# A change to a kernel

A Trainium2 kernel in Tile. Each change is traced through the code before it is run; then its result is given, and at the end why.

## The inputs

From the reference program:

~~~python
kernel_name = 'mk_xattn_seq_d1_seqx_r2_da25b8'
~~~

The reference program's inputs, by name, type and shape:

~~~text
x: float32 [4, 2048, 512]
ctx_1024: float32 [4, 77, 512]
mask_BxSxS2_bk1: bool [4, 2048, 77]
L0_xattn_wq: float32 [512, 512]
L0_xattn_wk: float32 [512, 512]
L0_xattn_wv: float32 [512, 512]
L0_xattn_wo: float32 [512, 512]
L0_xattn_gamma: float32 [512]
L0_xattn_beta: float32 [512]
~~~

## The kernel

This version passes the check below.

~~~python
import contextlib
from contextlib import ExitStack
import concourse.bass as bass
import concourse.tile as tile
from concourse import mybir
from concourse._compat import with_exitstack
F32 = mybir.dt.float32
F32R = mybir.dt.float32r
BF16 = mybir.dt.bfloat16
U8 = mybir.dt.uint8
AF = mybir.ActivationFunctionType
ALU = mybir.AluOpType
AX = mybir.AxisListType
PSUM = bass.MemoryType.PSUM
P = 128
D = 512
H = 16
HD = 32
NK = 77
TAIL_K = 19
NK2 = NK + TAIL_K
NP = H // 2
PW = 160
GH = 4
NG = H // GH
HEADS = [GH * g + j for j in range(GH) for g in range(NG)]
NC_D = D // P
BLK = 256
MASKED = -3.0e38
EPS = 1.0e-5
WARM = 10
NPB = 3
TAILV = 8
LONE = 4
KSCALE = 1.0 / HD**0.5
@with_exitstack
def xattn_layernorm(
    ctx: ExitStack,
    tc: tile.TileContext,
    x: bass.AP,
    xT: bass.AP,
    ctxT: bass.AP,
    mask: bass.AP,
    wq: bass.AP,
    wk: bass.AP,
    wv: bass.AP,
    wo: bass.AP,
    gamma: bass.AP,
    beta: bass.AP,
    out: bass.AP,
):
    nc = tc.nc
    NB = mask.shape[0]
    TPB = mask.shape[2]
    NT = NB * TPB
    NBLK = NT // 2
    ctx.enter_context(tc.manual_schedule())
    const = ctx.enter_context(tc.tile_pool(name="const", bufs=1))
    sb = ctx.enter_context(tc.tile_pool(name="sb", bufs=2))
    ps = ctx.enter_context(tc.tile_pool(name="ps", bufs=8, space=PSUM))
    def bank(name):
        return ps.tile([P, 512], F32, tag="mm", name=name)
    const.tile([P, 96], F32, name="pad")
    wqh = const.tile([P, NC_D, D], F32R, name="wqh")
    wql = const.tile([P, NC_D, D], F32R, name="wql")
    woh = const.tile([P, NC_D, D], F32R, name="woh")
    wol = const.tile([P, NC_D, D], F32R, name="wol")
    kct = const.tile([P, NG, NB, NK2], F32, name="kct")
    vsb = const.tile([NK2, NB, D], F32, name="vsb")
    gam = const.tile([P, D], F32, name="gam")
    bet = const.tile([P, D], F32, name="bet")
    small = const.tile([P, 128], F32, name="small")
    mhalf, mneg, gates = small[:, 0:2], small[:, 2:4], small[:, 4:5]
    pbuf = [const.tile([P, NP, PW], F32, name=f"pbuf{i}") for i in range(NPB)]
    vm = small[:NK2, 64:128].rearrange("p (a r) -> p a r", a=2)
    stage_a = sb.tile([P, 2, NC_D, D], F32, tag="PT", name="stage_a")
    stage_b = sb.tile([P, 2, NC_D, D], F32, tag="PT", name="stage_b")
    ctx_f = sb.tile([P, NC_D, NB, NK2], F32, tag="B", name="ctx_f")
    ctx_h = sb.tile([P, NC_D, NB, NK2], F32R, tag="B", name="ctx_h")
    wvh = [sb.tile([P, D], F32R, tag="o", bufs=6, name=f"wvh{c}") for c in range(NC_D)]
    wv2 = [sb.tile([P, 2, D], F32R, tag=t, name=f"wvl{t}") for t in ("AH", "AL")]
    wvl = [wv2[c // 2][:, c % 2] for c in range(NC_D)]
    ctx_2 = [sb.tile([P, 2, NB, NK2], F32R, tag=t, name=f"ctx_l{t}") for t in ("AH", "AL")]
    ctx_s = [[ctx_h[:, c], ctx_2[c // 2][:, c % 2]] for c in range(NC_D)]
    def wview(w, c):
        return w[c * P : (c + 1) * P, :]
    def split(hi, lo, src):
        nc.scalar.copy(hi, src)
        nc.vector.tensor_tensor(lo, src, hi.bitcast(F32), ALU.subtract)
    def keys_of(h):
        return slice(TAIL_K, NK2) if h % 2 == 0 else slice(0, NK)
    blk, qd, qp, bat, pts = {}, {}, {}, {}, {}
    scs, nmax, sums, bts, at, pas = {}, {}, {}, {}, {}, {}
    xr, od, pos, mvs, rns, vd, ris, oe = {}, {}, {}, {}, {}, {}, {}, {}
    def load_xT(b):
        f = sb.tile([P, NC_D, BLK], F32, tag="xtf", name=f"xtf_{b}")
        nc.sync.dma_start(f, xT[b])
        blk[b] = [None, f]
    def cast_xT(b):
        h = sb.tile([P, NC_D, BLK], F32R, tag="xth", bufs=3, name=f"xth_{b}")
        nc.scalar.copy(h, blk[b][1])
        blk[b][0] = h
    def split_xT(b):
        h, f = blk[b]
        l = sb.tile([P, NC_D, BLK], F32R, tag="xtl", name=f"xtl_{b}")
        eng = nc.vector if b == 1 else nc.gpsimd
        eng.tensor_tensor(l, f, h.bitcast(F32), ALU.subtract)
        blk[b] = [h, l]
    def q_half(b, half):
        h, l = blk[b]
        if half == 0:
            qd[b] = sb.tile([P, NG, BLK], F32, tag="q", name=f"q_{b}")
        pq = bank(f"pq_{b}_{half}")
        for i in range(2):
            m = 2 * half + i
            ms = slice(m * P, (m + 1) * P)
            n = 0
            for c in range(NC_D):
                for w, r in ((wqh, h), (wqh, l), (wql, h)):
                    nc.tensor.matmul(
                        pq[:, i * BLK : (i + 1) * BLK], w[:, c, ms], r[:, c, :], start=(n == 0), stop=(n == 11)
                    )
                    n += 1
        qp[b, half] = pq
    def q_evac(b, half):
        pv = qp.pop((b, half)).rearrange("p (m r) -> p m r", m=2)
        nc.vector.tensor_copy(qd[b][:, 2 * half : 2 * half + 2, :], pv)
    def keys_part(pks, m, cs):
        for c in cs:
            n = 0
            for w, i in ((woh, 0), (woh, 1), (wol, 0)):
                nc.tensor.matmul(
                    pks[m][:, : NB * (NK + 1)],
                    w[:, c, m * P : (m + 1) * P],
                    ctx_s[c][i][:, :, : NK + 1],
                    start=(c == 0 and n == 0),
                    stop=(c == NC_D - 1 and n == 2),
                )
                n += 1
    def keys_evac(pks, m):
        for i, eng in ((m, nc.scalar), (m + 1, nc.vector)):
            pk = pks[i][:, : NB * (NK + 1)].rearrange("p (b k) -> p b k", b=NB)[:, :, :NK]
            for dst, src in ((kct[:, i, :, TAIL_K:], pk), (kct[:, i, :, :TAIL_K], pk[:, :, NK - TAIL_K :])):
                if eng is nc.scalar:
                    eng.activation(dst, src, AF.Copy, scale=KSCALE)
                else:
                    eng.tensor_scalar(dst, src, KSCALE, None, ALU.mult)
    def value_rows():
        vi = sb.tile([NK2, 2, 32], F32, tag="o", bufs=6, name="vi")
        for q0 in range(0, NK2, 32):
            for a, (z0, z1) in enumerate(((NK, NK2), (NK - TAIL_K, NK))):
                nc.vector.memset(vi[q0 : q0 + 32, a], 1.0)
                lo, hi = max(z0, q0), min(z1, q0 + 32)
                if lo < hi:
                    nc.vector.memset(vi[q0 : q0 + 32, a, lo - q0 : hi - q0], 0.0)
        nc.vector.transpose(vm, vi)
    def values(b):
        pv = bank(f"pv_{b}")
        n = 0
        for c in range(NC_D):
            for i, v in ((0, wvh), (0, wvl), (1, wvh)):
                nc.tensor.matmul(pv[:NK2, :], ctx_s[c][i][:, b, :], v[c], start=(n == 0), stop=(n == 11))
                n += 1
        vd[b] = pv
    def values_evac(b):
        pv = vd.pop(b)[:NK2].rearrange("p (q a d) -> p q a d", a=2, d=HD)
        for a in range(2):
            nc.vector.tensor_scalar(
                vsb[:, b].rearrange("p (q a d) -> p q a d", a=2, d=HD)[:, :, a], pv[:, :, a], vm[:, a, 0:1], None, ALU.mult
            )
    def load_wv():
        for c in range(NC_D):
            nc.sync.dma_start(stage_b[:, 0, c], wview(wv, c))
            nc.gpsimd.dma_start(wvh[c], wview(wv, c))
    def gate(src):
        nc.gpsimd.tensor_copy(gates, src)
    def split_wv():
        for c in range(NC_D):
            nc.vector.tensor_tensor(wvl[c], stage_b[:, 0, c], wvh[c].bitcast(F32), ALU.subtract)
    def load_wo():
        for c in range(NC_D):
            nc.sync.dma_start(stage_b[:, 1, c], wview(wo, c))
        nc.gpsimd.dma_start(woh, wo.rearrange("(c p) e -> p c e", p=P))
        nc.sync.dma_start(gam, gamma.to_broadcast((P, D)))
        nc.sync.dma_start(bet, beta.to_broadcast((P, D)))
    def split_wo(c):
        nc.vector.tensor_tensor(wol[:, c], stage_b[:, 1, c], woh[:, c].bitcast(F32), ALU.subtract)
    def load_mask(b):
        m8 = sb.tile([P, TPB, NK], U8, tag="m8", bufs=1, name=f"m8_{b}")
        nc.sync.dma_start(m8, mask[b])
        mb = sb.tile([P, TPB, NK2], BF16, tag="mb", name=f"mb_{b}")
        nz = sb.tile([P, TPB], F32, tag="nz", name=f"nz_{b}")
        bat[b] = (mb, nz, m8)
    def mask_bias(b, ts=slice(0, TPB)):
        mb, nz, m8 = bat[b]
        nc.vector.tensor_scalar(mb[:, ts, TAIL_K:], m8[:, ts], MASKED, None, ALU.mult)
        nc.vector.tensor_copy(mb[:, ts, :TAIL_K], mb[:, ts, NK:])
    def mask_nan(b):
        mb, nz, m8 = bat[b]
        nc.vector.tensor_reduce(nz, m8, AX.X, ALU.min)
        nc.vector.tensor_scalar(nz, nz, 3.0e38, 10.0, ALU.mult, ALU.mult)
        nc.vector.tensor_scalar(nz, nz, 0.0, EPS, ALU.mult, ALU.add)
    def scores(t):
        b = t // 2
        qs = qd[b]
        rs = slice((t % 2) * P, (t % 2) * P + P)
        nmax[t] = sb.tile([P, H], F32, tag="nm", bufs=3, name=f"nm_{t}")
        sums[t] = sb.tile([P, H], F32, tag="sum", bufs=3, name=f"sum_{t}")
        sc = scs[t] = [bank(f"sc_{t}_{j}") for j in range(GH)]
        for g in range(NG):
            for j in range(GH):
                q = slice(HD * j, HD * (j + 1))
                nc.tensor.matmul(
                    sc[j][:, g * NK : (g + 1) * NK],
                    qs[q, g, rs],
                    kct[q, g, t // TPB, keys_of(j)],
                    start=True,
                    stop=True,
                )
    def maxima(t, lo, hi):
        pb = pbuf[t % NPB]
        mb = bat[t // TPB][0]
        nm = nmax[t]
        for h in HEADS[lo:hi]:
            g, j = divmod(h, GH)
            nc.vector.tensor_tensor_reduce(
                pb[:, h // 2, (h % 2) * NK : (h % 2 + 1) * NK],
                scs[t][j][:, g * NK : (g + 1) * NK],
                mb[:, t % TPB, keys_of(h)],
                -1.0,
                3.0e38,
                ALU.add,
                ALU.min,
                accum_out=nm[:, h : h + 1],
            )
    def exps(t, lo, hi):
        pb = pbuf[t % NPB]
        for h in HEADS[lo:hi]:
            nc.scalar.activation(
                pb[:, h // 2, (h % 2) * NK : (h % 2 + 1) * NK],
                pb[:, h // 2, (h % 2) * NK : (h % 2 + 1) * NK],
                AF.Exp,
                bias=nmax[t][:, h : h + 1],
                scale=-1.0,
                accum_out=sums[t][:, h : h + 1],
            )
    def recip(t):
        ris[t] = sb.tile([P, H], F32, tag="ri", bufs=3, name=f"ri_{t}")
        nc.vector.reciprocal(ris[t], sums[t])
    def normalise(t):
        pv = pbuf[t % NPB][:, :, : 2 * NK].rearrange("p q (a k) -> p q a k", a=2)
        rv = ris[t].rearrange("p (q a) -> p q a", a=2)[:, :, :, None]
        nc.gpsimd.tensor_tensor(pv, pv, rv.to_broadcast((P, NP, 2, NK)), ALU.mult)
    def half_view(ap, r):
        return ap.rearrange("p (g r a) -> p g r a", r=2, a=2)[:, :, r]
    def recip_half(t, r):
        if r == 0:
            ris[t] = sb.tile([P, H], F32, tag="ri", bufs=3, name=f"ri_{t}")
        nc.vector.reciprocal(half_view(ris[t], r), half_view(sums[t], r))
    def normalise_half(t, r):
        pv = pbuf[t % NPB].rearrange("p (g r) w -> p g r w", r=2)[:, :, r, : 2 * NK]
        pv = pv.rearrange("p g (a k) -> p g a k", a=2)
        rv = half_view(ris[t], r)[:, :, :, None]
        nc.gpsimd.tensor_tensor(pv, pv, rv.to_broadcast((P, NG, 2, NK)), ALU.mult)
    def transp(t):
        b, tt = divmod(t, 2)
        if tt == 0:
            bts[b] = sb.tile([P, 5, NP, 2, 32], F32, tag="B", name=f"B_{b}")
        nc.vector.transpose(
            bts[b][:, :, :, tt, :].rearrange("p c q r -> p q c r"),
            pbuf[t % NPB].rearrange("p q (c r) -> p q c r", c=5),
        )
    def regroup(b, queues=(nc.sync,)):
        pts[b] = sb.tile([P, 4, 2, NP * 2 * 32], F32, tag="PT", name=f"PT_{b}")
        pt = pts[b]
        bt = bts[b].rearrange("p c q t r -> p c (q t r)")
        n = 0
        for c in range(3):
            src = bt[:, 2:3].to_broadcast((P, 2, NP * 2 * 32)) if c == 2 else bt[:, c : c + 4 : 3]
            for i in range(4):
                queues[n % len(queues)].dma_start(pt[32 * c : 32 * c + 32, i], src[32 * i : 32 * i + 32])
                n += 1
    def av(b):
        pt = pts[b].rearrange("p i a (q t r) -> p i a q t r", q=NP, t=2)
        for i in range(2):
            pas[b, i] = bank(f"pa_{b}_{i}")
        for g in range(NG):
            for j in range(GH):
                h = g * GH + j
                nc.tensor.matmul(
                    pas[b, g // 2][HD * j : HD * (j + 1), (g % 2) * BLK : (g % 2 + 1) * BLK],
                    vsb[:, 2 * b // TPB, HD * h : HD * (h + 1)],
                    pt[:NK2, :, h % 2, h // 2].rearrange("p i t r -> p t i r"),
                    start=True,
                    stop=True,
                )
    def av_hi(b, i):
        if i == 0:
            at[b] = [sb.tile([P, NG, BLK], F32R, tag=t, name=f"{t}_{b}") for t in ("AH", "AL")]
        nc.scalar.copy(at[b][0][:, 2 * i : 2 * i + 2], pas[b, i].rearrange("p (m r) -> p m r", m=2))
    def av_lo(b, i):
        hv = at[b][0][:, 2 * i : 2 * i + 2]
        pv = pas[b, i].rearrange("p (m r) -> p m r", m=2)
        nc.vector.tensor_tensor(at[b][1][:, 2 * i : 2 * i + 2], pv, hv.bitcast(F32), ALU.subtract)
    def av_evac(b):
        for i in range(2):
            av_hi(b, i)
            av_lo(b, i)
    def load_x(t):
        xr[t] = sb.tile([P, D], F32, tag="xr", bufs=4, name=f"xr_{t}")
        nc.sync.dma_start(xr[t], x[t * P : (t + 1) * P, :])
    def o_proj(t):
        b, tt = divmod(t, 2)
        rs = slice(tt * P, tt * P + P)
        ah, al = at[b]
        pos[t] = bank(f"po_{t}")
        for c in range(NC_D):
            for n, (a, w) in enumerate(((ah, woh), (ah, wol), (al, woh))):
                nc.tensor.matmul(
                    pos[t],
                    a[:, c, rs],
                    w[:, c, :],
                    start=(c == 0 and n == 0),
                    stop=(c == NC_D - 1 and n == 2),
                )
    def residual(t):
        b, tt = divmod(t, 2)
        if t >= NT - LONE - 2:
            if tt == 0:
                oe[b] = sb.tile([P, 2, D], F32, tag="xtl", name=f"o_{t}") if b < NBLK - 1 else sb.tile(
                    [P, 2, D], F32, tag="xth", bufs=3, name=f"o_{t}"
                )
            o = od[t] = oe[b][:, tt]
        else:
            o = od[t] = sb.tile([P, D], F32, tag="o", bufs=6, name=f"o_{t}")
        nc.vector.tensor_tensor(o, pos.pop(t), xr.pop(t), ALU.add)
    def moments(t):
        b, tt = divmod(t, 2)
        st = sb.tile([P, 6], F32, tag="st", bufs=3, name=f"st_{t}")
        nc.vector.bn_stats(st, od[t])
        if tt == 0:
            mvs[b] = sb.tile([P, 2, 2], F32, tag="mv", bufs=3, name=f"mv_{b}")
            rns[b] = sb.tile([P, 2, 2], F32, tag="rn", bufs=3, name=f"rn_{b}")
        mv, rn = mvs[b], rns[b]
        nc.vector.bn_aggr(mv[:, tt, :], st)
        nz = bat[t // TPB][1]
        lone = t >= NT - LONE
        if lone or tt == 1:
            j = slice(tt, tt + 1) if lone else slice(0, 2)
            k = (t - tt) % TPB
            nc.gpsimd.tensor_tensor(rn[:, 0, j], mv[:, j, 1], nz[:, k + j.start : k + j.stop], ALU.add)
            nc.gpsimd.tensor_tensor(rn[:, 0, j], rn[:, 0, j], mhalf[:, j], ALU.pow)
            if t < NT - TAILV:
                nc.gpsimd.tensor_tensor(rn[:, 1, :], mv[:, :, 0], rn[:, 0, :], ALU.mult)
                nc.gpsimd.tensor_tensor(rn[:, 1, :], rn[:, 1, :], mneg, ALU.mult)
    def stats(t):
        residual(t)
        moments(t)
    def scale(t):
        o = od[t]
        b, tt = divmod(t, 2)
        mv, rn = mvs[b], rns[b]
        if t >= NT - TAILV:
            nc.vector.scalar_tensor_tensor(o, o, mv[:, tt, 0:1], gam, ALU.subtract, ALU.mult)
            nc.vector.scalar_tensor_tensor(o, o, rn[:, 0, tt : tt + 1], bet, ALU.mult, ALU.add)
        else:
            nc.scalar.activation(o, o, AF.Identity, bias=rn[:, 1, tt : tt + 1], scale=rn[:, 0, tt : tt + 1])
    def affine(t):
        o = od[t]
        nc.gpsimd.tensor_tensor(o, o, gam, ALU.mult)
        nc.gpsimd.tensor_tensor(o, o, bet, ALU.add)
    def store(t):
        nc.sync.dma_start(out[t * P : (t + 1) * P, :], od.pop(t))
    nc.gpsimd.memset(mhalf, -0.5)
    nc.gpsimd.memset(mneg, -1.0)
    for pb in pbuf:
        nc.gpsimd.memset(pb[:, :, 2 * NK :], 0.0)
    warm = const.tile([P, D], BF16, name="warm")
    nc.vector.memset(warm, 0.0)
    pw = bank("pw")
    for i in range(WARM):
        nc.tensor.matmul(pw, warm[:, :P], warm, start=True, stop=True)
    x0f = sb.tile([P, NC_D, BLK], F32, tag="xtf", name="xtf_0")
    x0h = sb.tile([P, NC_D, BLK], F32R, tag="xth", bufs=3, name="xth_0")
    x0l = sb.tile([P, NC_D, BLK], F32R, tag="xtl", name="xtl_0")
    blk[0] = [x0h, x0l]
    qd[0] = sb.tile([P, NG, BLK], F32, tag="q", name="q_0")
    for c in range(NC_D):
        nc.sync.dma_start(x0f[:, c], xT[0, :, c])
        nc.sync.dma_start(stage_a[:, 0, c], wview(wq, c))
    for c in range(0, NC_D, 2):
        nc.sync.dma_start(ctx_f[:, c : c + 2], ctxT[:, c : c + 2])
    for c in range(NC_D):
        nc.sync.dma_start(stage_a[:, 1, c], wview(wk, c))
    load_mask(0)
    load_xT(1)
    value_rows()
    pq0 = [bank(f"pq_0_{m}") for m in range(NG)]
    for c in range(NC_D):
        split(x0h[:, c], x0l[:, c], x0f[:, c])
        split(wqh[:, c], wql[:, c], stage_a[:, 0, c])
        for m in range(NG):
            for n, (w, r) in enumerate(((wqh, x0h), (wqh, x0l), (wql, x0h))):
                nc.tensor.matmul(
                    pq0[m][:, :BLK],
                    w[:, c, m * P : (m + 1) * P],
                    r[:, c, :],
                    start=(c == 0 and n == 0),
                    stop=(c == NC_D - 1 and n == 2),
                )
    for c in range(NC_D):
        split(ctx_s[c][0], ctx_s[c][1], ctx_f[:, c])
        split(woh[:, c], wol[:, c], stage_a[:, 1, c])
    for m in range(0, NG, 2):
        nc.scalar.copy(qd[0][:, m], pq0[m][:, :BLK])
        nc.vector.tensor_copy(qd[0][:, m + 1], pq0[m + 1][:, :BLK])
    pks = [bank(f"pk_{m}") for m in range(NG)]
    for m in range(NG):
        keys_part(pks, m, (0, 1))
    for m in range(NG):
        keys_part(pks, m, (2, 3))
    cast_xT(1)
    split_xT(1)
    q_half(1, 0)
    mask_bias(0, slice(0, 1))
    gate(stage_a[:, 1, NC_D - 1, D - 1 :])
    load_wv()
    for m in range(0, NG, 2):
        keys_evac(pks, m)
    load_xT(2)
    for u in range(0, NT - 3, 2):
        n = u // 2
        m, k = divmod(u, TPB)
        if 3 <= n + 3 < NBLK:
            load_xT(n + 3)
        for t in (u - 4, u - 3):
            if t >= 0:
                load_x(t)
        scores(u)
        maxima(u, 0, H // 2)
        q_evac(n + 1, 0)
        maxima(u, H // 2, H)
        if n + 2 < NBLK:
            cast_xT(n + 2)
        exps(u, 0, 3 * H // 4)
        for v in list(vd):
            values_evac(v)
        if n + 2 < NBLK:
            split_xT(n + 2)
        if u == 0:
            mask_bias(0, slice(1, TPB))
            split_wv()
        if u >= 6:
            o_proj(u - 6)
        for v in {2: (1,)}.get(u, ()):
            values(v)
        q_half(n + 1, 1)
        if u >= 6:
            residual(u - 6)
            moments(u - 6)
        if u:
            transp(u - 1)
            regroup(n - 1)
        if u >= 8:
            scale(u - 8)
            scale(u - 7)
        exps(u, 3 * H // 4, H)
        if u >= 8:
            affine(u - 8)
        q_evac(n + 1, 1)
        if u == 0:
            load_wo()
        if u == 2:
            split_wo(0)
            split_wo(1)
        if k == TPB - 6 and m + 1 < NB:
            load_mask(m + 1)
        if k == TPB - 4 and m + 1 < NB:
            mask_bias(m + 1)
        if k == TPB - 2 and m + 1 < NB:
            mask_nan(m + 1)
        if u + 1 == NT - 3:
            break
        scores(u + 1)
        maxima(u + 1, 0, 3 * H // 4)
        recip(u)
        maxima(u + 1, 3 * H // 4, H)
        exps(u + 1, 0, H // 4)
        normalise(u)
        if u >= 8:
            affine(u - 7)
        for v in list(vd):
            values_evac(v)
        if u >= 4:
            av(n - 2)
            av_hi(n - 2, 0)
            av_hi(n - 2, 1)
        exps(u + 1, H // 4, H)
        if u >= 5:
            o_proj(u - 5)
        if u >= 4:
            av_lo(n - 2, 0)
        if u >= 5:
            residual(u - 5)
        if u >= 4:
            av_lo(n - 2, 1)
        transp(u)
        for v in {0: (0,), 2: (2, 3)}.get(u, ()):
            values(v)
        q_half(n + 2, 0)
        if u >= 5:
            moments(u - 5)
        if u == 0:
            mask_nan(0)
        if u == 2:
            split_wo(2)
            split_wo(3)
        recip(u + 1)
        normalise(u + 1)
        if u >= 8:
            store(u - 8)
            store(u - 7)
    A, L = NT - 3, NBLK - 1
    scores(A)
    maxima(A, 0, H)
    recip(A - 1)
    normalise(A - 1)
    affine(A - 8)
    av(L - 3)
    av_hi(L - 3, 0)
    av_hi(L - 3, 1)
    exps(A, 0, H)
    o_proj(A - 6)
    av_lo(L - 3, 0)
    av_lo(L - 3, 1)
    residual(A - 6)
    scores(A + 1)
    maxima(A + 1, 0, H)
    recip(A)
    transp(A - 1)
    normalise(A)
    exps(A + 1, 0, H)
    moments(A - 6)
    store(A - 9)
    store(A - 8)
    o_proj(A - 5)
    transp(A)
    regroup(L - 1, (nc.sync, nc.sync, nc.gpsimd))
    scores(A + 2)
    maxima(A + 2, 0, H)
    av(L - 2)
    av_hi(L - 2, 0)
    av_hi(L - 2, 1)
    recip(A + 1)
    normalise(A + 1)
    av_lo(L - 2, 0)
    av_lo(L - 2, 1)
    residual(A - 5)
    moments(A - 5)
    load_x(A - 3)
    exps(A + 2, 0, H)
    o_proj(A - 4)
    recip_half(A + 2, 0)
    normalise_half(A + 2, 0)
    residual(A - 4)
    transp(A + 1)
    load_x(A - 2)
    recip_half(A + 2, 1)
    normalise_half(A + 2, 1)
    scale(A - 7)
    scale(A - 6)
    o_proj(A - 3)
    av(L - 1)
    av_hi(L - 1, 0)
    av_hi(L - 1, 1)
    transp(A + 2)
    regroup(L, (nc.sync, nc.scalar, nc.gpsimd))
    av_lo(L - 1, 0)
    av_lo(L - 1, 1)
    moments(A - 4)
    affine(A - 7)
    residual(A - 3)
    load_x(A - 1)
    moments(A - 3)
    o_proj(A - 2)
    residual(A - 2)
    load_x(A)
    moments(A - 2)
    affine(A - 6)
    store(A - 7)
    store(A - 6)
    o_proj(A - 1)
    av(L)
    av_evac(L)
    residual(A - 1)
    load_x(A + 1)
    moments(A - 1)
    o_proj(A)
    scale(A - 5)
    store(A - 5)
    residual(A)
    load_x(A + 2)
    moments(A)
    scale(A - 4)
    store(A - 4)
    o_proj(A + 1)
    residual(A + 1)
    moments(A + 1)
    scale(A - 3)
    scale(A - 2)
    store(A - 3)
    store(A - 2)
    scale(A - 1)
    store(A - 1)
    o_proj(A + 2)
    residual(A + 2)
    moments(A + 2)
    for f in (A, A + 1, A + 2):
        scale(f)
        store(f)
def kernel(
    x,
    ctx_1024,
    mask_BxSxS2_bk1,
    L0_xattn_wq,
    L0_xattn_wk,
    L0_xattn_wv,
    L0_xattn_wo,
    L0_xattn_gamma,
    L0_xattn_beta,
):
    import numpy as np
    import concourse.bacc as bacc
    from concourse.bass_utils import run_bass_kernel_spmd
    x = np.asarray(x)
    c = np.asarray(ctx_1024)
    mk = np.asarray(mask_BxSxS2_bk1)
    B, S, Dm = x.shape
    NKc = c.shape[1]
    N = B * S
    xf = np.ascontiguousarray(x.reshape(N, Dm))
    arrays = {
        "x": xf,
        "xT": np.ascontiguousarray(xf.reshape(N // BLK, BLK, Dm // P, P).transpose(0, 3, 2, 1)),
        "ctxT": np.ascontiguousarray(
            np.concatenate([c, c[:, NK - TAIL_K :]], 1).reshape(B, NK2, Dm // P, P).transpose(3, 2, 0, 1)
        ),
        "mask": np.ascontiguousarray(mk.reshape(B, S // P, P, NKc).transpose(0, 2, 1, 3)),
        "wq": np.ascontiguousarray(L0_xattn_wq),
        "wk": np.ascontiguousarray(L0_xattn_wk),
        "wv": np.ascontiguousarray(L0_xattn_wv),
        "wo": np.ascontiguousarray(L0_xattn_wo),
        "gamma": np.ascontiguousarray(L0_xattn_gamma).reshape(1, Dm),
        "beta": np.ascontiguousarray(L0_xattn_beta).reshape(1, Dm),
    }
    nc = bacc.Bacc("TRN2", target_bir_lowering=False, num_devices=1)
    args = [
        nc.dram_tensor(n, a.shape, mybir.dt.from_np(a.dtype), kind="ExternalInput").ap() for n, a in arrays.items()
    ]
    o = nc.dram_tensor("out", (N, Dm), F32, kind="ExternalOutput").ap()
    with tile.TileContext(nc, schedule_with_timeline_sim=True) as tc:
        xattn_layernorm(tc, *args, o)
    r = run_bass_kernel_spmd(nc, [arrays], core_ids=[0])
    return r.results[0]["out"].reshape(B, S, Dm)
~~~

## The check

Each version is built for the chip and then run in the instruction-level simulator with its race detector on. The run must end, and the outputs must be finite and agree with the reference within bounds. A version can fail by a data race, a semaphore race, a deadlock, NaN or inf, wrong values, a read of memory that it has not written, or a refusal by the build. The simulator fills memory that was never written with NaN and refuses most reads of bytes that still belong to an earlier tile. Tile gives a tile its slot at its first write; tiles of one tag take their slots in the order in which the code first writes them, while other ready work may be reordered; a deadlock over slots is found when the kernel is built.

## Change 1, to the kernel above

~~~diff
--- before.py
+++ after.py
@@ -26,6 +26,7 @@
 HEADS = [GH * g + j for j in range(GH) for g in range(NG)]
 NC_D = D // P
 BLK = 256
+GRP = 2 * BLK
 MASKED = -3.0e38
 EPS = 1.0e-5
 WARM = 10
@@ -77,7 +78,7 @@
     stage_b = sb.tile([P, 2, NC_D, D], F32, tag="PT", name="stage_b")
     ctx_f = sb.tile([P, NC_D, NB, NK2], F32, tag="B", name="ctx_f")
     ctx_h = sb.tile([P, NC_D, NB, NK2], F32R, tag="B", name="ctx_h")
-    wvh = [sb.tile([P, D], F32R, tag="o", bufs=6, name=f"wvh{c}") for c in range(NC_D)]
+    wvh = [sb.tile([P, D], F32R, tag="o", bufs=8, name=f"wvh{c}") for c in range(NC_D)]
     wv2 = [sb.tile([P, 2, D], F32R, tag=t, name=f"wvl{t}") for t in ("AH", "AL")]
     wvl = [wv2[c // 2][:, c % 2] for c in range(NC_D)]
     ctx_2 = [sb.tile([P, 2, NB, NK2], F32R, tag=t, name=f"ctx_l{t}") for t in ("AH", "AL")]
@@ -89,42 +90,41 @@
         nc.vector.tensor_tensor(lo, src, hi.bitcast(F32), ALU.subtract)
     def keys_of(h):
         return slice(TAIL_K, NK2) if h % 2 == 0 else slice(0, NK)
-    blk, qd, qp, bat, pts = {}, {}, {}, {}, {}
+    fx, gx, qd, qp, bat, pts = {}, {}, {}, {}, {}, {}
     scs, nmax, sums, bts, at, pas = {}, {}, {}, {}, {}, {}
-    xr, od, pos, mvs, rns, vd, ris, oe = {}, {}, {}, {}, {}, {}, {}, {}
-    def load_xT(b):
-        f = sb.tile([P, NC_D, BLK], F32, tag="xtf", name=f"xtf_{b}")
-        nc.sync.dma_start(f, xT[b])
-        blk[b] = [None, f]
-    def cast_xT(b):
-        h = sb.tile([P, NC_D, BLK], F32R, tag="xth", bufs=3, name=f"xth_{b}")
-        nc.scalar.copy(h, blk[b][1])
-        blk[b][0] = h
-    def split_xT(b):
-        h, f = blk[b]
-        l = sb.tile([P, NC_D, BLK], F32R, tag="xtl", name=f"xtl_{b}")
-        eng = nc.vector if b == 1 else nc.gpsimd
-        eng.tensor_tensor(l, f, h.bitcast(F32), ALU.subtract)
-        blk[b] = [h, l]
-    def q_half(b, half):
-        h, l = blk[b]
-        if half == 0:
-            qd[b] = sb.tile([P, NG, BLK], F32, tag="q", name=f"q_{b}")
-        pq = bank(f"pq_{b}_{half}")
-        for i in range(2):
-            m = 2 * half + i
-            ms = slice(m * P, (m + 1) * P)
-            n = 0
-            for c in range(NC_D):
-                for w, r in ((wqh, h), (wqh, l), (wql, h)):
-                    nc.tensor.matmul(
-                        pq[:, i * BLK : (i + 1) * BLK], w[:, c, ms], r[:, c, :], start=(n == 0), stop=(n == 11)
-                    )
-                    n += 1
-        qp[b, half] = pq
-    def q_evac(b, half):
-        pv = qp.pop((b, half)).rearrange("p (m r) -> p m r", m=2)
-        nc.vector.tensor_copy(qd[b][:, 2 * half : 2 * half + 2, :], pv)
+    od, pos, mvs, rns, vd, ris = {}, {}, {}, {}, {}, {}
+    def load_xT(g, c):
+        fx[g, c] = sb.tile([P, 2, GRP], F32, tag="xtf", name=f"xtf_{g}_{c}")
+        nc.sync.dma_start(fx[g, c], xT[g, :, c : c + 2])
+    def cast_xT(g, c):
+        if c == 0:
+            gx[g] = [sb.tile([P, NC_D, GRP], F32R, tag=t, name=f"{t}_{g}") for t in ("xth", "xtl")]
+        nc.scalar.copy(gx[g][0][:, c : c + 2], fx[g, c])
+    def split_xT(g, c):
+        h, l = (a[:, c : c + 2] for a in gx[g])
+        nc.gpsimd.tensor_tensor(l, fx.pop((g, c)), h.bitcast(F32), ALU.subtract)
+    def q_rows(pq, m, g, rs):
+        h, l = gx[g]
+        n = 0
+        for c in range(NC_D):
+            for w, r in ((wqh, h), (wqh, l), (wql, h)):
+                nc.tensor.matmul(pq, w[:, c, m * P : (m + 1) * P], r[:, c, rs], start=(n == 0), stop=(n == 11))
+                n += 1
+    def q_visit(g, m):
+        if g and m == 0:
+            qd[g] = sb.tile([P, NG, GRP], F32, tag="q", name=f"q_{g}")
+        pq = qp[g, m] = bank(f"pq_{g}_{m}")
+        if g:
+            q_rows(pq, m, g, slice(0, GRP))
+        else:
+            for i in range(2):
+                q_rows(pq[:, i * BLK : (i + 1) * BLK], m + i, 0, slice(BLK, GRP))
+    def q_evac(g, m):
+        pq = qp.pop((g, m))
+        if g:
+            nc.vector.tensor_copy(qd[g][:, m, :], pq)
+        else:
+            nc.vector.tensor_copy(qd[0][:, m : m + 2, BLK:], pq.rearrange("p (m r) -> p m r", m=2))
     def keys_part(pks, m, cs):
         for c in cs:
             n = 0
@@ -146,7 +146,7 @@
                 else:
                     eng.tensor_scalar(dst, src, KSCALE, None, ALU.mult)
     def value_rows():
-        vi = sb.tile([NK2, 2, 32], F32, tag="o", bufs=6, name="vi")
+        vi = sb.tile([NK2, 2, 32], F32, tag="o", bufs=8, name="vi")
         for q0 in range(0, NK2, 32):
             for a, (z0, z1) in enumerate(((NK, NK2), (NK - TAIL_K, NK))):
                 nc.vector.memset(vi[q0 : q0 + 32, a], 1.0)
@@ -201,9 +201,8 @@
         nc.vector.tensor_scalar(nz, nz, 3.0e38, 10.0, ALU.mult, ALU.mult)
         nc.vector.tensor_scalar(nz, nz, 0.0, EPS, ALU.mult, ALU.add)
     def scores(t):
-        b = t // 2
-        qs = qd[b]
-        rs = slice((t % 2) * P, (t % 2) * P + P)
+        qs = qd[t // 4]
+        rs = slice((t % 4) * P, (t % 4) * P + P)
         nmax[t] = sb.tile([P, H], F32, tag="nm", bufs=3, name=f"nm_{t}")
         sums[t] = sb.tile([P, H], F32, tag="sum", bufs=3, name=f"sum_{t}")
         sc = scs[t] = [bank(f"sc_{t}_{j}") for j in range(GH)]
@@ -307,8 +306,8 @@
             av_hi(b, i)
             av_lo(b, i)
     def load_x(t):
-        xr[t] = sb.tile([P, D], F32, tag="xr", bufs=4, name=f"xr_{t}")
-        nc.sync.dma_start(xr[t], x[t * P : (t + 1) * P, :])
+        od[t] = sb.tile([P, D], F32, tag="o", bufs=8, name=f"o_{t}")
+        nc.sync.dma_start(od[t], x[t * P : (t + 1) * P, :])
     def o_proj(t):
         b, tt = divmod(t, 2)
         rs = slice(tt * P, tt * P + P)
@@ -324,16 +323,7 @@
                     stop=(c == NC_D - 1 and n == 2),
                 )
     def residual(t):
-        b, tt = divmod(t, 2)
-        if t >= NT - LONE - 2:
-            if tt == 0:
-                oe[b] = sb.tile([P, 2, D], F32, tag="xtl", name=f"o_{t}") if b < NBLK - 1 else sb.tile(
-                    [P, 2, D], F32, tag="xth", bufs=3, name=f"o_{t}"
-                )
-            o = od[t] = oe[b][:, tt]
-        else:
-            o = od[t] = sb.tile([P, D], F32, tag="o", bufs=6, name=f"o_{t}")
-        nc.vector.tensor_tensor(o, pos.pop(t), xr.pop(t), ALU.add)
+        nc.vector.tensor_tensor(od[t], pos.pop(t), od[t], ALU.add)
     def moments(t):
         b, tt = divmod(t, 2)
         st = sb.tile([P, 6], F32, tag="st", bufs=3, name=f"st_{t}")
@@ -380,24 +370,25 @@
     pw = bank("pw")
     for i in range(WARM):
         nc.tensor.matmul(pw, warm[:, :P], warm, start=True, stop=True)
-    x0f = sb.tile([P, NC_D, BLK], F32, tag="xtf", name="xtf_0")
-    x0h = sb.tile([P, NC_D, BLK], F32R, tag="xth", bufs=3, name="xth_0")
-    x0l = sb.tile([P, NC_D, BLK], F32R, tag="xtl", name="xtl_0")
-    blk[0] = [x0h, x0l]
-    qd[0] = sb.tile([P, NG, BLK], F32, tag="q", name="q_0")
+    for c in range(0, NC_D, 2):
+        fx[0, c] = sb.tile([P, 2, GRP], F32, tag="xtf", name=f"xtf_0_{c}")
+    gx[0] = [sb.tile([P, NC_D, GRP], F32R, tag=t, name=f"{t}_0") for t in ("xth", "xtl")]
+    qd[0] = sb.tile([P, NG, GRP], F32, tag="q", name="q_0")
+    x0h, x0l = (a[:, :, :BLK] for a in gx[0])
     for c in range(NC_D):
-        nc.sync.dma_start(x0f[:, c], xT[0, :, c])
+        nc.sync.dma_start(fx[0, c // 2 * 2][:, c % 2, :BLK], xT[0, :, c, :BLK])
         nc.sync.dma_start(stage_a[:, 0, c], wview(wq, c))
     for c in range(0, NC_D, 2):
         nc.sync.dma_start(ctx_f[:, c : c + 2], ctxT[:, c : c + 2])
     for c in range(NC_D):
         nc.sync.dma_start(stage_a[:, 1, c], wview(wk, c))
     load_mask(0)
-    load_xT(1)
+    for c in range(0, NC_D, 2):
+        nc.sync.dma_start(fx[0, c][:, :, BLK:], xT[0, :, c : c + 2, BLK:])
     value_rows()
     pq0 = [bank(f"pq_0_{m}") for m in range(NG)]
     for c in range(NC_D):
-        split(x0h[:, c], x0l[:, c], x0f[:, c])
+        split(x0h[:, c], x0l[:, c], fx[0, c // 2 * 2][:, c % 2, :BLK])
         split(wqh[:, c], wql[:, c], stage_a[:, 0, c])
         for m in range(NG):
             for n, (w, r) in enumerate(((wqh, x0h), (wqh, x0l), (wql, x0h))):
@@ -412,49 +403,64 @@
         split(ctx_s[c][0], ctx_s[c][1], ctx_f[:, c])
         split(woh[:, c], wol[:, c], stage_a[:, 1, c])
     for m in range(0, NG, 2):
-        nc.scalar.copy(qd[0][:, m], pq0[m][:, :BLK])
-        nc.vector.tensor_copy(qd[0][:, m + 1], pq0[m + 1][:, :BLK])
+        nc.scalar.copy(qd[0][:, m, :BLK], pq0[m][:, :BLK])
+        nc.vector.tensor_copy(qd[0][:, m + 1, :BLK], pq0[m + 1][:, :BLK])
     pks = [bank(f"pk_{m}") for m in range(NG)]
     for m in range(NG):
         keys_part(pks, m, (0, 1))
     for m in range(NG):
         keys_part(pks, m, (2, 3))
-    cast_xT(1)
-    split_xT(1)
-    q_half(1, 0)
+    for c in range(0, NC_D, 2):
+        split(*(a[:, c : c + 2, BLK:] for a in gx[0]), fx[0, c][:, :, BLK:])
+    q_visit(0, 0)
     mask_bias(0, slice(0, 1))
     gate(stage_a[:, 1, NC_D - 1, D - 1 :])
     load_wv()
     for m in range(0, NG, 2):
         keys_evac(pks, m)
-    load_xT(2)
+    for c in range(0, NC_D, 2):
+        fx[1, c] = stage_a[:, 0, c : c + 2]
+        nc.sync.dma_start(fx[1, c], xT[1, :, c : c + 2])
+    for c in range(0, NC_D, 2):
+        load_xT(2, c)
+    NGRP = NT // 4
+    early = {0: [(0, 2)], 1: [(1, 0), (1, 1)], 2: [(1, 2), (1, 3)]}
+    casts = {0: [(1, 0), (1, 2)], 2: [(2, 0), (2, 2)]}
+    def visits(u):
+        return early.get(u) or [divmod(u + 5, 4)] * (u + 5 < 4 * NGRP)
+    def pieces(u):
+        return casts.get(u) or [((u + 8) // 4, u % 4)] * (u + 8 < 4 * NGRP)
+    evac = [(0, 0)]
     for u in range(0, NT - 3, 2):
         n = u // 2
         m, k = divmod(u, TPB)
-        if 3 <= n + 3 < NBLK:
-            load_xT(n + 3)
+        for q in pieces(u + 2):
+            if u >= 4:
+                load_xT(*q)
         for t in (u - 4, u - 3):
             if t >= 0:
                 load_x(t)
         scores(u)
         maxima(u, 0, H // 2)
-        q_evac(n + 1, 0)
+        for q in evac:
+            q_evac(*q)
         maxima(u, H // 2, H)
-        if n + 2 < NBLK:
-            cast_xT(n + 2)
+        for q in pieces(u):
+            cast_xT(*q)
         exps(u, 0, 3 * H // 4)
         for v in list(vd):
             values_evac(v)
-        if n + 2 < NBLK:
-            split_xT(n + 2)
+        for q in pieces(u):
+            split_xT(*q)
         if u == 0:
             mask_bias(0, slice(1, TPB))
             split_wv()
         if u >= 6:
             o_proj(u - 6)
-        for v in {2: (1,)}.get(u, ()):
+        for v in {2: (0,), 4: (2, 3)}.get(u, ()):
             values(v)
-        q_half(n + 1, 1)
+        for q in visits(u):
+            q_visit(*q)
         if u >= 6:
             residual(u - 6)
             moments(u - 6)
@@ -467,7 +473,8 @@
         exps(u, 3 * H // 4, H)
         if u >= 8:
             affine(u - 8)
-        q_evac(n + 1, 1)
+        for q in visits(u):
+            q_evac(*q)
         if u == 0:
             load_wo()
         if u == 2:
@@ -505,9 +512,13 @@
         if u >= 4:
             av_lo(n - 2, 1)
         transp(u)
-        for v in {0: (0,), 2: (2, 3)}.get(u, ()):
+        for v in {2: (1,)}.get(u, ()):
             values(v)
-        q_half(n + 2, 0)
+        evac = visits(u + 1)
+        for q in evac:
+            q_visit(*q)
+        if u == 2:
+            load_xT(*pieces(4)[0])
         if u >= 5:
             moments(u - 5)
         if u == 0:
@@ -641,7 +652,7 @@
     xf = np.ascontiguousarray(x.reshape(N, Dm))
     arrays = {
         "x": xf,
-        "xT": np.ascontiguousarray(xf.reshape(N // BLK, BLK, Dm // P, P).transpose(0, 3, 2, 1)),
+        "xT": np.ascontiguousarray(xf.reshape(N // GRP, GRP, Dm // P, P).transpose(0, 3, 2, 1)),
         "ctxT": np.ascontiguousarray(
             np.concatenate([c, c[:, NK - TAIL_K :]], 1).reshape(B, NK2, Dm // P, P).transpose(3, 2, 0, 1)
         ),
@@ -653,7 +664,7 @@
         "gamma": np.ascontiguousarray(L0_xattn_gamma).reshape(1, Dm),
         "beta": np.ascontiguousarray(L0_xattn_beta).reshape(1, Dm),
     }
-    nc = bacc.Bacc("TRN2", target_bir_lowering=False, num_devices=1)
+    nc = bacc.Bacc("TRN2", target_bir_lowering=False, num_devices=1, dynamic_dma_scratch_size=8192)
     args = [
         nc.dram_tensor(n, a.shape, mybir.dt.from_np(a.dtype), kind="ExternalInput").ap() for n, a in arrays.items()
     ]
~~~

### Trace

1. The diff, hunk by hunk.
   - `GRP` = 512.
   - Tag "o" goes from 6 to 8 slots at `wvh`, `vi` and `load_x`.
   - The q path works on 512-row groups: `fx` (tag "xtf", [P,2,512]), `gx` (tags "xth"/"xtl", [P,4,512], 2 slots each), `qd` (tag "q", [P,4,512]). PSUM banks come from `q_visit`.
   - `scores` indexes `qd[t // 4]`.
   - `load_x` loads x into an "o" tile, and `residual` adds in place. Tag "xr" and `oe` are gone.
   - The prologue loads group 0 in two halves. Group 1 is staged in `stage_a[:, 0]`, and group 2 goes to "xtf".
   - The loop uses `visits`, `pieces` and `evac`. The values move to u=2 and u=4.
   - The host layout of xT becomes 512 rows wide. The DMA scratch becomes 8192.

2. Sizes. The four batches named in `values` give NB=4. For TPB, 8 is taken for the hand run, so NT=32 and A=29.

3. Is there space? Bytes per partition, const: 384 + 32768 + 6144 + 8192 + 4096 + 512 + 15360 + 1024 = 68480. Pool `sb`: PT 32768, B 20480, o 16384, AH and AL 16384, xtf 8192, xth 16384, xtl 16384, q 16384, mask tiles about 3780, small tiles about 860. The total is about 216480. The Trainium skill (SBUF) gives 224 KiB active less the descriptor scratch; with scratch 8192 that is 221184. About 4.7 KB remain. With 16384 of scratch the sum would not fit, so the constructor argument is load-bearing. The gpsimd DMAs are row-sized transfers; the largest, `woh`, is 512 rows of 2 KB, about 32 per engine. The space closes under these sizes.

4. Who writes group 0? `fx[0, c // 2 * 2][:, c % 2, :BLK]` receives [P,256] per c; `fx[0, c][:, :, BLK:]` receives [P,2,256]. Both precede their splits. `split(*(...), fx[0, c][:, :, BLK:])` fills columns 256..511 of the two `gx[0]` tiles before `q_visit(0, 0)`, whose `q_rows` reads `slice(BLK, GRP)`. The first half goes through `pq0` into `qd[0][:, m, :BLK]`. (0,0) is evacuated at u=0 by `evac = [(0, 0)]`, and (0,2) by the `visits(0)` loop. `scores(2)` first needs rows 256 and up, at u=2. This closes.

5. Group 1 in `stage_a[:, 0, c : c + 2]`: the shape is [P,2,512], which equals the source. wq's copy was last read by `split(wqh...)`, earlier in code and tracked as a write after read. Casts and splits run at u=0. PT_0 is first written by `regroup(0)` at u=2, after those reads. PT_1 comes at u=4, after `split_wo(3)` at u=2. This closes.

6. "xtf" has two slots. (2,0) and (2,2) take group 0's slots after its splits. (3,0) is loaded at the end of u=2, after group 2's splits in u=2. (3,2) loads at u=4 and (4,0) at u=6, after (3,0) is split at u=4. The last is `pieces(22)` = (7,2), loaded at u=20. Each piece is loaded before its cast.

7. "xth"/"xtl" dropped from three and two slots to two each. gx[2] is written at u=2; gx[0]'s last reader is `q_visit(0,2)` at u=0. gx[3] is written at u=4; gx[1]'s last reader is (1,3) in `visits(2)`. gx[4] at u=8 follows (2,3) at u=6. Do visits precede casts? (2,0) runs in the second half of u=2, after both group 2 casts; (3,0) at the end of u=6, after (3,2) is cast in u=6; (7,0) is `visits(23)` in u=22, after (7,2). No slot or order fault.

8. "q": qd[1] is complete at u=2 for `scores(4)`. (2,3) is evacuated at u=6, before `scores(8)`. qd[2]'s first write, at u=4, follows `scores(3)`; qd[3]'s at u=8 follows `scores(7)`. The last visit is (7,3) at u=26, before `scores(28)`. `visits(27)` and `visits(28)` are empty lists, so nothing is popped twice.

9. PSUM tiles over 8 banks, in order of first write: pw, four `pq0`, four pk, pq_0_0, sc_0 (4), pq_0_2, sc_1 (4), pq_1_0, pq_1_1, sc_2 (4), pv_0, pq_1_2, pq_1_3, sc_3 (4), pv_1, pq_2_0, sc_4 (4), pv_2, pv_3, pq_2_1, sc_5 (4), pa_0 (2), pq_2_2. Eight places apart in that order: pq_1_3 follows pq_1_0, evacuated after the first half of `maxima(2)`; pq_2_0 follows pv_0, evacuated in the second half of u=2; sc_5_0 follows pq_2_0, evacuated at u=4; pq_2_2 follows pv_3, evacuated before `av`. In steady state po_1 takes po_0, after its residual. Every reader precedes in code. A matmul of N=512 fp32 fills exactly one bank. In (0,m) the second `start` clears bits of a finished half, whose data remains, as the Trainium skill (PSUM) states.

10. Are two `bank` tiles named pq_0_0 a collision, one from `pq0` and one from `q_visit`? Python handles differ, and allocation goes by tag "mm"; no printed line looks a tile up by its name. A builder's check on names is not visible.

11. The delayed values. `ctx_h` (tag "B") is now read until `values(2)` and `values(3)` at u=4, while `transp(2)` at u=2 writes B_1. Does this lock? If B_1 takes `ctx_h`'s slot, DVE waits for PE. PE's path there is `values(1)`, `q_visit(2,0)`, `scores(4)`, `values(2)`, `values(3)`. Its banks are released by `maxima(3)` and evacuations that precede `transp(2)`; qd[1] was evacuated in the first half of u=2; gx[2] comes from ACT and gpsimd work issued earlier. PE needs nothing behind `transp(2)`, so it advances and frees the slot. If B_0's slot is free instead, the wait ends with `regroup(0)`. AH_0 at u=4 follows `values(3)`, so ctx_2 is free. vsb batch 0 is evacuated at u=2, ahead of `av(0)` at u=4.

12. "o" with 8 slots, first writes: vi, wvh0..3, o_0, and so on. o_4 at u=8 takes wvh0, last read at u=4. o_8 at u=12 takes o_0, stored at u=8. Tail: o_26 to o_31 take o_18 to o_23; `store(A - 8)` precedes `load_x(A)`, and `store(A - 6)` precedes `load_x(A + 1)` and `load_x(A + 2)`. Each load precedes its residual. The in-place add has one PSUM input and an identical SBUF pattern, legal on DVE.

13. Weighing. No stale read, lost write or cyclic wait follows from the lines. The riskiest new access is `transp(2)` against `ctx_h`, closed by PE's independence in step 11. The narrow space total and the repeated bank name are the residual doubts. The forecast is a pass.

Verdict before the run: it passes the check (chance of passing: 80 in 100).

### Result

The version passed the check. It also gave the right result on a Trainium2 chip.

## Why change 1 passed

A near version deadlocked:

~~~text
DeadlockException: Deadlock detected!
Tile AH_0_891 (needed by I-893, InstTensorCopy from kernel.py::304) is waiting for a slot of tag 'AH' of pool 'sb' (bufs=2); all of that tag's slots are held by ctx_lAH_89, wvlAH_87.
If the tiles on a line above must be live at the same time, raise bufs= for their tag or give some of them another tag.
  line 668, in kernel: with tile.TileContext(nc, schedule_with_timeline_sim=True) as tc:
~~~

From that version to this one (the hunks that bear on the fault; 10 others are left out):

~~~diff
--- before.py
+++ after.py
@@ -453,5 +458,5 @@
         if u >= 6:
             o_proj(u - 6)
-        for v in {4: (1,), 6: (3,)}.get(u, ()):
+        for v in {2: (0,), 4: (2, 3)}.get(u, ()):
             values(v)
         for q in visits(u):
@@ -509,11 +513,11 @@
             av_lo(n - 2, 1)
         transp(u)
-        for v in {2: (0,), 4: (2,)}.get(u, ()):
+        for v in {2: (1,)}.get(u, ()):
             values(v)
         evac = visits(u + 1)
         for q in evac:
             q_visit(*q)
-        if u == 0:
-            load_xT(2)
+        if u == 2:
+            load_xT(*pieces(4)[0])
         if u >= 5:
             moments(u - 5)
~~~

The easiest place to break was the move of `values` later in the loop. Each `values(b)` reads `ctx_s` and `wvl`, so it keeps `ctx_2` and `wv2` alive. Their first tiles, `ctx_lAH` and `wvlAH`, fill both slots of tag "AH", which `at[0]` needs when `av_hi(n - 2, 0)` runs at u=4.

Here the calls are `{2: (0,), 4: (2, 3)}` in the first half of a trip and `{2: (1,)}` in the second. The last, `values(3)`, is therefore written before `av(n - 2)` and `av_hi` of u=4, and nothing it waits for lies behind AH_0. Both holders finish and the slots come free.

The near version had `{4: (1,), 6: (3,)}` and `{2: (0,), 4: (2,)}`. There `values(2)` comes after the AH_0 copy, and `values(3)` at u=6 comes after `o_proj(u - 6)`, which reads `at[0]`. The message names that wait: AH_0 (I-893) needs a slot of 'AH', all held by ctx_lAH_89 and wvlAH_87. The likely cycle is AH_0's copy waiting on `values(3)`, queued on TensorE behind `o_proj(0)`, which needs AH_0. The message prints the holders, not that chain. The deciding rule, slots released only after a tile's last access (here its last reader), comes from Tile.

The trace in hindsight. The forecast was right. Step 11 decided it: "AH_0 at u=4 follows `values(3)`, so ctx_2 is free". It names only `ctx_2`; the message shows `wvlAH` as the other holder, and the same order frees that too. Steps 2, 3 and 12, and the last pieces and visits named in steps 6 to 8, rested on an assumed TPB of 8. Recounted with it, step 3's 216480 bytes against 221184 leaves 4704. The result settles the narrow space and step 10's repeated bank name; `pq_0_2` repeats as well.

To carry over. When readers of prologue tiles are moved later in an unrolled loop, check that the last reader is still written before the first write of the next tile sharing that tag, or at least that nothing it queues behind needs that new tile.
